# Feed-forward weight staging with four early row slots, later token tiles moved to another buffer, and third-tile work pulled forward

A Trainium2 kernel in raw Bass, reviewed for correctness before it was run.

## The reference

~~~python
import numpy as np
import jax
import jax.numpy as jnp
def _softmax(x, axis=-1):
    return jax.nn.softmax(x, axis=axis)
def _gelu(x):
    return jax.nn.gelu(x, approximate=True)
def _silu(x):
    return jax.nn.silu(x)
def _sigmoid(x):
    return jax.nn.sigmoid(x)
def _layernorm(x, axis=-1, eps=1e-05):
    m = jnp.mean(x, axis=axis, keepdims=True)
    v = jnp.var(x, axis=axis, keepdims=True)
    return (x - m) / jnp.sqrt(v + eps)
def _scatter_add(tgt, idx, src, axis=0):
    return tgt.at[idx].add(src)
def _segment_sum(src, seg, n):
    return jax.ops.segment_sum(src, seg, n)
kernel_name = 'mk_perceiver_d1_seqx_r2_d7e19f'
def setup_inputs(seed: int=0):
    np.random.seed(seed)
    _w = jnp.asarray
    def _rec_inputs():
        import jax
        import jax.numpy as jnp
        _rk = jax.random.key(seed)
        x = -7.109e-05 + 0.9999 * jax.random.normal(jax.random.fold_in(_rk, 1), (64, 32, 2048), jnp.float32)
        _lenS = 32 - jax.random.randint(jax.random.fold_in(_rk, 7), (64,), 0, max(1, 32 // 4) + 1, jnp.int32)
        _lenS2 = 257 - jax.random.randint(jax.random.fold_in(_rk, 8), (64,), 0, max(1, 257 // 4) + 1, jnp.int32)
        _ctx_4096P = jax.random.normal(jax.random.fold_in(_rk, 11), (64, 16, 2048), jnp.float32)
        _ctx_4096c = jax.random.dirichlet(jax.random.fold_in(_rk, 511), 0.3 * jnp.ones((16,), jnp.float32), (64, 257))
        _ctx_4096t = jnp.einsum('bsk,bkd->bsd', _ctx_4096c, _ctx_4096P)
        _ctx_4096t = _ctx_4096t * jax.lax.rsqrt(jnp.mean(jnp.square(_ctx_4096t)) + 1e-12) * 0.953939
        ctx_4096 = -0.00010331 + 0.999899 * (_ctx_4096t + 0.3 * jax.random.normal(jax.random.fold_in(_rk, 611), (64, 257, 2048), jnp.float32))
        return (x, ctx_4096)
    x, ctx_4096 = _rec_inputs()
    def _L0_xattn_setup():
        import jax, jax.numpy as jnp
        import numpy as np
        key = jax.random.key(seed)
        k1, k2 = jax.random.split(key)
        B, Lq, Lk, D = (16, 512, 1024, 2048)
        query = jax.random.normal(k1, (B, Lq, D), dtype=jnp.float32)
        key_t = jax.random.normal(k2, (B, Lk, D), dtype=jnp.float32)
        return {'query': query, 'key': key_t}
    _L0_xattn_all = _L0_xattn_setup()
    _L0_xattn_in = {k: v for k, v in _L0_xattn_all.items() if k in ()}
    del _L0_xattn_all
    def _L0_attn_setup():
        import jax, jax.numpy as jnp
        import numpy as np
        EMB_DIM = 2048
        N_HEADS = 32
        QKV_DIM = EMB_DIM // N_HEADS
        B, S = (4, 2048)
        key = jax.random.key(seed)
        ks = jax.random.split(key, 7)
        std = 1.0 / np.sqrt(EMB_DIM)
        x = jax.random.normal(ks[0], (B, S, EMB_DIM), dtype=jnp.float32)
        Wq = jax.random.normal(ks[1], (EMB_DIM, QKV_DIM, N_HEADS), dtype=jnp.float32) * std
        bq = jnp.zeros((QKV_DIM, N_HEADS), dtype=jnp.float32)
        Wk = jax.random.normal(ks[2], (EMB_DIM, QKV_DIM, 1), dtype=jnp.float32) * std
        bk = jnp.zeros((QKV_DIM, 1), dtype=jnp.float32)
        Wv = jax.random.normal(ks[3], (EMB_DIM, QKV_DIM, 1), dtype=jnp.float32) * std
        bv = jnp.zeros((QKV_DIM, 1), dtype=jnp.float32)
        return {'x': x, 'Wq': Wq, 'bq': bq, 'Wk': Wk, 'bk': bk, 'Wv': Wv, 'bv': bv}
    _L0_attn_all = _L0_attn_setup()
    _L0_attn_in = {k: v for k, v in _L0_attn_all.items() if k in ('Wq', 'bq', 'Wk', 'bk', 'Wv', 'bv')}
    del _L0_attn_all
    def _L0_ffn_setup():
        import jax, jax.numpy as jnp
        import numpy as np
        OUT, IN, GROUP = (2048, 2048, 32)
        NGROUPS = OUT * IN // GROUP
        key = jax.random.key(seed)
        k1, k2, k3, k4 = jax.random.split(key, 4)
        x = jax.random.normal(k1, (4, 1024, IN), dtype=jnp.float32)
        weight_q3 = jax.random.randint(k2, (NGROUPS, GROUP), 0, 8, dtype=jnp.int32)
        ranges = jnp.sort(jax.random.normal(k3, (NGROUPS, 2), dtype=jnp.float32), axis=-1)
        weight_ranges = ranges.astype(jnp.float16)
        bias = jax.random.normal(k4, (OUT,), dtype=jnp.float16)
        return {'x': x, 'weight_q3': weight_q3, 'weight_ranges': weight_ranges, 'bias': bias}
    _L0_ffn_all = _L0_ffn_setup()
    _L0_ffn_in = {k: v for k, v in _L0_ffn_all.items() if k in ('weight_q3', 'weight_ranges', 'bias')}
    del _L0_ffn_all
    return {'x': x, 'ctx_4096': ctx_4096, 'L0_attn_Wq': _L0_attn_in['Wq'], 'L0_attn_bq': _L0_attn_in['bq'], 'L0_attn_Wk': _L0_attn_in['Wk'], 'L0_attn_bk': _L0_attn_in['bk'], 'L0_attn_Wv': _L0_attn_in['Wv'], 'L0_attn_bv': _L0_attn_in['bv'], 'L0_ffn_weight_q3': _L0_ffn_in['weight_q3'], 'L0_ffn_weight_ranges': _L0_ffn_in['weight_ranges'], 'L0_ffn_bias': _L0_ffn_in['bias']}
def reference(x, ctx_4096, L0_attn_Wq, L0_attn_bq, L0_attn_Wk, L0_attn_bk, L0_attn_Wv, L0_attn_bv, L0_ffn_weight_q3, L0_ffn_weight_ranges, L0_ffn_bias):
    import jax
    import jax.numpy as jnp
    def _L0_xattn_ref(query, key):
        import jax, jax.numpy as jnp
        import numpy as np
        a = jnp.einsum('bqd,bkd->bqk', query, key)
        e = jax.nn.softmax(a, axis=-1)
        c = jnp.einsum('bqk,bkd->bqd', e, key)
        return c
    def _L0_attn_ref(x, Wq, bq, Wk, bk, Wv, bv):
        import jax, jax.numpy as jnp
        import numpy as np
        EMB_DIM = 2048
        N_HEADS = 32
        QKV_DIM = EMB_DIM // N_HEADS
        B, S = (4, 2048)
        q = jnp.einsum('bsD,Ddh->bsdh', x, Wq) + bq
        k = (jnp.einsum('bsD,Ddh->bsdh', x, Wk) + bk)[..., 0]
        v = (jnp.einsum('bsD,Ddh->bsdh', x, Wv) + bv)[..., 0]
        qkv_dim = q.shape[-2]
        n_heads = q.shape[-1]
        scale = 1.0 / jnp.sqrt(jnp.asarray(qkv_dim, dtype=q.dtype))
        scores = jnp.einsum('bsdh,bse->bsde', q, k) * scale
        p = jax.nn.softmax(scores, axis=-1)
        o = jnp.einsum('bsde,bse->bsd', p, v)
        out = jnp.broadcast_to(o[..., None], o.shape + (n_heads,))
        return out.reshape(x.shape[:-1] + (qkv_dim * n_heads,))
    def _L0_ffn_ref(x, weight_q3, weight_ranges, bias):
        import jax, jax.numpy as jnp
        import numpy as np
        OUT, IN, GROUP = (2048, 2048, 32)
        NGROUPS = OUT * IN // GROUP
        r = weight_ranges.astype(jnp.float32)
        x_min = r[:, 0:1]
        x_max = r[:, 1:2]
        w = weight_q3.astype(jnp.float32) / 7.0 * (x_max - x_min) + x_min
        w = w.reshape(OUT, IN)
        out = jnp.einsum('bsi,oi->bso', x, w) + bias.astype(jnp.float32)
        return out
    x = x + _L0_xattn_ref(_layernorm(x, axis=-1), ctx_4096)
    x = x + _L0_attn_ref(_layernorm(x, axis=-1), L0_attn_Wq, L0_attn_bq, L0_attn_Wk, L0_attn_bk, L0_attn_Wv, L0_attn_bv)
    x = x + _L0_ffn_ref(_layernorm(x, axis=-1), L0_ffn_weight_q3, L0_ffn_weight_ranges, L0_ffn_bias)
    return x
_drawn_inputs = setup_inputs
def setup_inputs(seed=0):
    import zlib
    import numpy as np
    out = dict(_drawn_inputs(seed))
    spreads = {'L0_attn_bq': (0.0, 0.1), 'L0_attn_bk': (0.0, 0.1), 'L0_attn_bv': (0.0, 0.1)}
    factors = {}
    for name, (base, spread) in spreads.items():
        noise = np.random.default_rng([zlib.crc32(name.encode()), seed]).standard_normal(out[name].shape)
        drawn = base * np.exp(spread * noise) if base else spread * noise
        out[name] = jnp.asarray(drawn.astype(out[name].dtype))
    for name, factor in factors.items():
        out[name] = (out[name] * factor).astype(out[name].dtype)
    return out
~~~

## The kernel before

This version passed the check below.

Parts that the change does not touch are left out, as marked.

~~~python
from contextlib import ExitStack
import concourse.bass as bass
from concourse import mybir
F32 = mybir.dt.float32
F16 = mybir.dt.float16
BF16 = mybir.dt.bfloat16
I32 = mybir.dt.int32
NS = 4
LEVELS = 7.0
ALU = mybir.AluOpType
ACT = mybir.ActivationFunctionType
AX = mybir.AxisListType
P = 128
EPS = 1e-5
LO = 2048.0
class Shared:
    def __init__(self, xa, x2, last, w_nat, xb, w_low_last, prod, w_high_last, xn1T, step_of, least_of, rng,
                 qkv, top, den, num, rden, o, q_rows, ranges, rng_loaded, rows_loaded, range_step, ranges_ready,
                 scaled, w_ready):
        self.xa, self.x2 = xa, x2
        self.last, self.w_nat = last, w_nat
        self.xb, self.w_low_last = xb, w_low_last
        self.prod, self.w_high_last = prod, w_high_last
        self.xn1T, self.step_of, self.least_of, self.rng = xn1T, step_of, least_of, rng
        self.qkv, self.top, self.den, self.num, self.rden, self.o = qkv, top, den, num, rden, o
        self.q_rows, self.ranges = q_rows, ranges
        self.rng_loaded, self.rows_loaded = rng_loaded, rows_loaded
        self.range_step, self.ranges_ready = range_step, ranges_ready
        self.scaled, self.w_ready = scaled, w_ready
def wait(eng, sem, value):
    if isinstance(value, int) and value <= 0:
        return
    eng.wait_ge(sem, value)
# ... lines 34 to 46 left out
def build(nc, x, ctx_kv, Wq, bq, Wk, bk, Wv, bv, q3, ranges, bias, out):
    B, Q, D = x.shape
    K = ctx_kv.shape[1]
    DH, H = Wq.shape[1], Wq.shape[2]
    NB = P // Q
    NT = B // NB
    DC = D // P
    KC = K // P
    DB = D // 512
    CPB = 512 // P
    NW = 3 * DH
    GROUP = q3.shape[1]
    G = D // GROUP
# ... lines 60 to 62 left out
    x2_dram = nc.dram_tensor("x2_scratch", (B * Q, D), F32).ap()
    with ExitStack() as ctx:
        def sb(name, shape, dt):
            return ctx.enter_context(nc.sbuf_tensor(name, shape, dt))
        def sem(name):
            return ctx.enter_context(nc.semaphore(name))
# ... lines 69 to 71 left out
        OT = D // P
        xa = sb("xa", [P, 2, D], F32)
        last = sb("last", [P, 2, D], F32)
        xb = sb("xb", [P, 2, D], F32)
        prod = sb("prod", [P, 2 * D], F32)
        xn1T = sb("xn1T", [P, DC, P], F32)
        steps = xn1T[:].rearrange("p c n -> p (c n)")
        shared = Shared(
            xa=xa, x2=xa,
            last=last, w_nat=last,
            xb=xb, w_low_last=xb[:].rearrange("p a d -> p (a d)").bitcast(F16)
                               .rearrange("p (c n) -> p c n", n=512),
            prod=prod[:].rearrange("p (s q k) -> p s q k", s=NS, k=DH),
            w_high_last=prod[:].bitcast(F16).rearrange("p (c n) -> p c n", n=512),
            xn1T=xn1T,
            step_of=steps[:, 0:OT * G].rearrange("p (t g) -> p t g", g=G),
            least_of=steps[:, OT * G:2 * OT * G].rearrange("p (t g) -> p t g", g=G),
            rng=xa[:, 0, :].bitcast(F16)[:, 0:OT * G * 2].rearrange("p (t g r) -> p t g r", g=G, r=2),
            qkv=sb("qkv", [P, 2, 3 * DH], F32),
            top=sb("top", [P, 2, DH], F32),
            den=sb("den", [P, DH], F32),
            num=sb("num", [P, DH], F32),
            rden=sb("rden", [P, DH], F32),
            o=sb("o", [P, DH], F32),
            q_rows=q3.rearrange("(t p g) r -> t p (g r)", p=P, g=G),
            ranges=ranges.rearrange("(t p g) r -> p t g r", p=P, g=G),
            rng_loaded=sem("rng_loaded"),
            rows_loaded=[sem(f"rows_loaded{n}") for n in range(2)],
            range_step=sem("range_step"),
            ranges_ready=sem("ranges_ready"),
            scaled=sem("scaled"),
            w_ready=sem("w_ready"))
        attention(nc, ident, consts, consts_ready, x_tok, ctx_kv, Wq, bq, Wk, bk, Wv, bv, x2_dram, shared,
                  NT, NB, Q, D, DC, KC, DB, CPB, DH, H, NW, GROUP, G)
        feed_forward(nc, ident, consts, x2_dram, bias, out_tok, shared, NT, D, DC, DB, CPB, DH, H, GROUP, G)
def scale_rows(nc, dve, w, t, GROUP, G):
    dve.wait_ge(w.rows_loaded[t % 2], 16 * (t // 2 + 1))
    nc.vector.tensor_tensor(w.w_nat[:, t % 2, :].rearrange("p (g r) -> p g r", r=GROUP),
                            w.w_nat[:, t % 2, :].bitcast(I32).rearrange("p (g r) -> p g r", r=GROUP),
                            w.step_of[:, t, :].unsqueeze(2).broadcast_to((P, G, GROUP)),
                            ALU.mult).then_inc(w.scaled, 1)
def add_least(nc, pool, w, t, GROUP, G):
    pool.wait_ge(w.scaled, t + 1)
    rows = w.w_nat[:, t % 2, :].rearrange("p (g r) -> p g r", r=GROUP)
    nc.gpsimd.tensor_tensor(rows, rows, w.least_of[:, t, :].unsqueeze(2).broadcast_to((P, G, GROUP)),
                            ALU.add).then_inc(w.w_ready, 1)
def norm_factors(nc, pool, link, stats, factors, consts):
    v, y, a, r, nb = (factors[:, n:n + 1] for n in range(5))
    minus_half, eps, three_halves, minus_one = (consts[:, n:n + 1] for n in range(4))
    link(nc.gpsimd.tensor_tensor(v, stats[:, 1:2], eps, ALU.add))
    link(nc.gpsimd.tensor_tensor(y, v, minus_half, ALU.pow))
    link(nc.gpsimd.tensor_tensor(a, y, y, ALU.mult))
    link(nc.gpsimd.tensor_tensor(a, a, v, ALU.mult))
    link(nc.gpsimd.tensor_tensor(a, a, minus_half, ALU.mult))
    link(nc.gpsimd.tensor_tensor(a, a, three_halves, ALU.add))
    link(nc.gpsimd.tensor_tensor(r, y, a, ALU.mult))
    link(nc.gpsimd.tensor_tensor(a, stats[:, 0:1], r, ALU.mult))
    return nc.gpsimd.tensor_tensor(nb, a, minus_one, ALU.mult)
NORM_LINKS = 8
NORM_CONSTS = (-0.5, EPS, 1.5, -1.0)
CONSTS_READY = 6
def attention(nc, ident, consts, consts_ready, x_tok, ctx_kv, Wq, bq, Wk, bk, Wv, bv, x2_dram, shared,
              NT, NB, Q, D, DC, KC, DB, CPB, DH, H, NW, GROUP, G):
    SCALE = float(DH) ** -0.5
    DS = DH // NS
    K0 = KC * P
    WRING = 3
    XN2_PAIR = 4
    PROJECT_AT = 8
    PV_ORDER = tuple(range(1, DB)) + (0,)
    EXP_AFTER = (1, 3, 5, 7)
    W_EARLY = 3
    with ExitStack() as ctx:
        def sb(name, shape, dt=F32):
            return ctx.enter_context(nc.sbuf_tensor(name, shape, dt))
        def psum(name, shape):
            return ctx.enter_context(nc.psum_tensor(name, shape, F32))
        def sem(name):
            return ctx.enter_context(nc.semaphore(name))
# ... lines 151 to 248 left out
        def _(sp):
            def load_x(i, p, freed=0):
                row0 = at(sp, i * P)
                wait(sp, residual_ready, freed)
                sp.dma_start(xa[:, p, :], x_tok[bass.ds(row0, P), :]).then_inc(x_loaded[p], 16)
            def load_last(i, p):
                batch = [at(sp, i * NB + b) for b in range(NB)]
# ... lines 256 to 277 left out
            def store_x2(m, p):
                row0 = at(sp, m * P)
                wait(sp, x2_ready, m + 1)
                sp.dma_start(x2_dram[bass.ds(row0, P), :], xb[:, p, :]).then_inc(x2_stored[p], 16)
            load_x(0, 0)
            load_first(0, 0)
# ... lines 284 to 298 left out
            sp.wait_ge(residual_ready, NT - 1)
            sp.dma_start(shared.rng, shared.ranges).then_inc(shared.rng_loaded, 16)
            sp.dma_start(last[:, 0, :].bitcast(I32), shared.q_rows[0]).then_inc(shared.rows_loaded[0], 16)
            sp.wait_ge(residual_ready, NT)
            sp.dma_start(last[:, 1, :].bitcast(I32), shared.q_rows[1]).then_inc(shared.rows_loaded[1], 16)
            for p in range(2):
                sp.wait_ge(x2_stored[p], 16 * (NT // 2 - 1))
        @block.tensor
        def _(pe):
            def turn(n, s, blocks):
                wait(pe, bank_emptied[s], n - 1)
                for j, block_in in enumerate(blocks):
                    mm = nc.tensor.transpose(bank[s][:, j * P:(j + 1) * P], block_in, ident[:])
                mm.then_inc(bank_full[s], 1)
            def turn_tokens(n, source):
                for u in range(4):
                    turn(n, u, [source[:, (4 * u + j) * P:(4 * u + j + 1) * P] for j in range(4)])
# ... lines 316 to 387 left out
        def _(act):
# ... lines 389 to 394 left out
            def exp_slice(m, s):
                act.wait_ge(prod_ready, m * NS + (s + 1))
                nc.scalar.activation(prod[:, s], prod[:, s], ACT.Exp, scale=SCALE).then_inc(exp_ready, 1)
            def empty_chunk(i, c):
                wait(act, chunk_scored, i * DC + (c - 3))
# ... lines 400 to 430 left out
        def _(dve):
            def stats1(i, p):
                dve.wait_ge(x_loaded[p], landed(i, p))
                wait(dve, factors1_ready, i)
                for d in range(DB):
                    nc.vector.bn_stats(bn1[:, d], xa[:, p, d * 512:(d + 1) * 512]).then_inc(bn1_step, 1)
                dve.wait_ge(bn1_step, (i + 1) * DB)
                pass_by(dve, dve_passed)
                nc.vector.bn_aggr(mv1[:], bn1[:].rearrange("p d s -> p (d s)")).then_inc(stats1_ready, 1)
            def normalise(i, factors_ready, xn_ready, target, source, factors):
                dve.wait_ge(factors_ready, i + 1)
                nc.vector.tensor_scalar(target, source, factors[:, 3:4], factors[:, 4:5], ALU.mult,
                                        ALU.add).then_inc(xn_ready, 1)
            def qkv_out(i, p):
                q, k = qkv[:, p, 0:DH], qkv[:, p, DH:2 * DH]
                dve.wait_ge(qkv_done, i)
                nc.vector.tensor_tensor(qkv[:, p], qkv_sums[:, 0:NW], bias_qkv[:], ALU.add).then_inc(qkv_read, 1)
                dve.wait_ge(qkv_read, i)
                nc.vector.tensor_reduce(kext[:, 0:1], k, AX.X, ALU.max).then_inc(ext_step, 1)
                nc.vector.tensor_reduce(kext[:, 1:2], k, AX.X, ALU.min).then_inc(ext_step, 1)
                dve.wait_ge(ext_step, i * 2)
                nc.vector.tensor_scalar(qlow[:], q, kext[:, 1:2], None, ALU.mult).then_inc(top_step, 1)
                dve.wait_ge(top_step, i)
                nc.vector.scalar_tensor_tensor(top[:, p], q, kext[:, 0:1], qlow[:],
                                               ALU.mult, ALU.max).then_inc(top_ready, 1)
            def sum_probs(m, s):
                dve.wait_ge(exp_ready, m * NS + (s + 1))
                nc.vector.tensor_reduce(den[:, s * DS:(s + 1) * DS], prod[:, s], AX.X,
                                        ALU.add).then_inc(den_ready, 1)
            def sum_weighted(m, s):
                dve.wait_ge(weighted_ready, m * NS + (s + 1))
                nc.vector.tensor_reduce(num[:, s * DS:(s + 1) * DS], prod[:, s], AX.X,
                                        ALU.add).then_inc(num_ready, 1)
            def finish_self(m):
                dve.wait_ge(den_ready, m * NS + NS)
                nc.vector.reciprocal(rden[:], den[:]).then_inc(rden_step, 1)
                dve.wait_ge(rden_step, m + 1)
                dve.wait_ge(num_ready, m * NS + NS)
                nc.vector.tensor_tensor(o[:], num[:], rden[:], ALU.mult).then_inc(o_ready, 1)
            def sum_heads(c):
                dve.wait_ge(w_loaded[c % WRING], 16 * (c // WRING + 1))
                nc.vector.tensor_reduce(wqkv[:, c, 0:DH],
                                        wstage[c % WRING].rearrange("p (d h) -> p d h", h=H),
                                        AX.X, ALU.add).then_inc(w_summed, 1)
            def score_last(i, p):
                dve.wait_ge(last_loaded[p], i * (8 * NB) + (16 - 8 * p) * NB)
# ... lines 477 to 480 left out
            def tile(i, p):
# ... lines 482 to 500 left out
                if more:
                    dve.wait_ge(bank_full[3], xn2_use(i) if late(i, 1) else xn1_use(i))
                    dve.wait_ge(last_scored, i + 1)
                    normalise(i + 1, factors1_ready, xn1_ready, xn[:], xa[:, 1 - p, :], nf1)
# ... lines 505 to 513 left out
                nc.vector.tensor_scalar(row[:, 1:2], row[:, 0:1], s_last[:, p:p + 1], -1.0, ALU.max,
                                        ALU.mult).then_inc(negmax_ready, 1)
                dve.wait_ge(probs_ready, (i + 1) * 2)
                link(nc.vector.tensor_tensor(row[:, 4:5], row[:, 2:3], row[:, 3:4], ALU.add))
# ... lines 518 to 521 left out
                nc.vector.scalar_tensor_tensor(xb[:, p, :], last[:, p, :], row[:, 6:7], xa[:, p, :], ALU.mult,
                                               ALU.add).then_inc(residual_ready, 1)
                if isinstance(i, int) and i == 1:
                    qkv_out(i, 0)
                dve.wait_ge(residual_ready, i + 1)
                wait(dve, factors2_ready, i)
                for n, d in enumerate(PV_ORDER):
                    part = xb[:, p, d * 512:(d + 1) * 512]
                    dve.wait_ge(pv_filled, i * DB + (n + 1))
                    nc.vector.scalar_tensor_tensor(part, pvb[n % 2][:], row[:, 5:6], part, ALU.mult,
                                                   ALU.add).then_inc(pv_emptied, 1)
                    dve.wait_ge(pv_emptied, i * DB + (n + 1))
                    nc.vector.bn_stats(bn2[:, d], part).then_inc(bn2_step, 1)
                dve.wait_ge(bn2_step, (i + 1) * DB)
                pass_by(dve, dve_passed)
                nc.vector.bn_aggr(mv2[:], bn2[:].rearrange("p d s -> p (d s)")).then_inc(stats2_ready, 1)
                if isinstance(i, int) and i == NT - 1:
# ... lines 539 to 541 left out
                    nc.vector.tensor_scalar(shared.least_of, shared.rng[:, :, :, 0], LO, None,
                                            ALU.mult).then_inc(shared.ranges_ready, 1)
                    dve.wait_ge(shared.range_step, 1)
                    nc.vector.tensor_scalar(shared.step_of, shared.step_of, LO / LEVELS, None,
                                            ALU.mult).then_inc(shared.ranges_ready, 1)
                if more:
                    dve.wait_ge(bank_full[3], xn1_use(i + 1))
                if isinstance(i, int) and i == 0:
                    score_last(1, 1)
                dve.wait_ge(last_scored, i + 2 if more else NT)
                normalise(i, factors2_ready, xn2_ready, xn[:], xb[:, p, :], nf2)
            stats1(0, 0)
# ... lines 554 to 556 left out
            nc.vector.tensor_reduce(bias_qkv[:, 0:DH], xb[:, 0, :].rearrange("p (d h) -> p d h", h=H), AX.X,
                                    ALU.add).then_inc(bias_step, 1)
            dve.wait_ge(bias_step, 1)
            tiles(dve, tile)
# ... lines 561 to 570 left out
        def _(pool):
            def factors(i, step, mv, nf, stats_ready, factors_ready, xn_ready):
                link = chain(pool, step, i * NORM_LINKS)
                pool.wait_ge(stats_ready, i + 1)
                wait(pool, xn_ready, i)
                norm_factors(nc, pool, link, mv, nf, consts).then_inc(factors_ready, 1)
            def product(m, p, s):
                n = m * NS + (s + 1)
                S = prod[:, s]
                nc.gpsimd.tensor_tensor(S, qkv[:, p, s * DS:(s + 1) * DS].unsqueeze(2).broadcast_to((P, DS, DH)),
                                        qkv[:, p, DH:2 * DH].unsqueeze(1).broadcast_to((P, DS, DH)),
                                        ALU.mult).then_inc(outer_step, 1)
                pool.wait_ge(outer_step, n)
                nc.gpsimd.tensor_tensor(S, S, top[:, p, s * DS:(s + 1) * DS].unsqueeze(2)
                                        .broadcast_to((P, DS, DH)), ALU.subtract).then_inc(prod_ready, 1)
            def weigh(m, p, s):
                pool.wait_ge(den_ready, m * NS + (s + 1))
                S = prod[:, s]
                nc.gpsimd.tensor_tensor(S, S, qkv[:, p, 2 * DH:3 * DH].unsqueeze(1).broadcast_to((P, DS, DH)),
                                        ALU.mult).then_inc(weighted_ready, 1)
            def products(m, p, slices):
                pool.wait_ge(top_ready, m + 1)
                for s in slices:
                    product(m, p, s)
            def add_self(m, p):
                pool.wait_ge(o_ready, m + 1)
                rows = xb[:, p, :].rearrange("p (d h) -> p d h", h=H)
                nc.gpsimd.tensor_tensor(rows, rows,
                                        o[:].unsqueeze(2).broadcast_to((P, DH, H)),
                                        ALU.add).then_inc(x2_ready, 1)
            def tile(i, p):
                for s in range(NS):
# ... lines 603 to 607 left out
                factors(i, norm2_step, mv2, nf2, stats2_ready, factors2_ready, xn2_ready)
            nc.gpsimd.memset(ident[:], 0.0).then_inc(consts_ready, 1)
            for n, value in enumerate(NORM_CONSTS):
                nc.gpsimd.memset(consts[:, n:n + 1], value).then_inc(consts_ready, 1)
            pool.wait_ge(consts_ready, CONSTS_READY - 1)
            nc.gpsimd.affine_select(out=ident[:], in_=ident[:], compare_op=ALU.not_equal, fill=1.0, base=0,
# ... lines 614 to 647 left out
def feed_forward(nc, ident, consts, x2_dram, bias, out_tok, shared, NT, D, DC, DB, CPB, DH, H, GROUP, G):
    SCALE = float(DH) ** -0.5
    DS = DH // NS
    SELF_ADDS = (5, 10)
    SELF_PRODUCTS = (5, 6, 7, 8)
    SELF_EXPS = (5, 6, 7, 8)
    SELF_SUMS = {5: (0,), 6: (1,), 7: (2,), 8: (3,), 9: (4, 5, 6, 7)}
    SELF_WEIGHS = {9: (0, 1, 2, 3)}
    SELF_FINISH = 9
    SELF_STORES = (7, 12)
    OT = D // P
    with ExitStack() as ctx:
        def sb(name, shape, dt=F32):
            return ctx.enter_context(nc.sbuf_tensor(name, shape, dt))
        def sem(name):
            return ctx.enter_context(nc.semaphore(name))
        w_high = [sb(f"w_high{d}", [P, DC, 512], F16)[:] for d in range(DB - 1)] + [shared.w_high_last]
        w_low = [sb(f"w_low{d}", [P, DC, 512], F16)[:] for d in range(DB - 1)] + [shared.w_low_last]
        bias_row = sb("bias_row", [P, D], F16)
        xn3 = sb("xn3", [P, D])
        w_nat, x2 = shared.w_nat, shared.x2
        xb, qkv, top, prod = shared.xb, shared.qkv, shared.top, shared.prod
        den, num, rden, o = shared.den, shared.num, shared.rden, shared.o
        x_high = sb("x_high", [P, 2, DC, P], F16)
        x_low = sb("x_low", [P, 2, DC, P], F16)
        x_small = sb("x_small", [P, 2, DC, P], F16)
        bn3 = sb("bn3", [P, DB, 6])
        mv3 = sb("mv3", [P, 2])
        nf3 = sb("nf3", [P, 5])
        bank = [ctx.enter_context(nc.psum_tensor(f"turned{n}", [P, 512], F32)) for n in range(4)]
        y = [ctx.enter_context(nc.psum_tensor(f"y{n}", [P, 512], F32)) for n in range(DB)]
# ... lines 679 to 704 left out
        TPB = CPB
# ... lines 706 to 713 left out
        def landed(i, p):
            return i * 8 + (16 - 8 * p)
        def rows_use(t):
            return t + 1 if t < TPB else t + 3
        def token_use(i):
            return TPB + 1 + i if isinstance(i, int) and i < 2 else i + (OT + 1)
        block = ctx.enter_context(nc.Block())
        @block.sync
        def _(sp):
            def load_x2(i, p, freed=None):
                row0 = at(sp, i * P)
                if freed is not None:
                    sp.wait_ge(*freed)
                sp.dma_start(x2[:, p, :], x2_dram[bass.ds(row0, P), :]).then_inc(x2_loaded[p], 16)
            def store(i, p, count):
                row0 = at(sp, i * P)
                sp.wait_ge(y_emptied, count)
                sp.dma_start(out_tok[bass.ds(row0, P), :], x2[:, p, :]).then_inc(out_stored[p], 16)
            def load_rows(t):
                sp.wait_ge(turned_full[3], rows_use(t - 2))
                sp.dma_start(w_nat[:, t % 2, :].bitcast(I32), shared.q_rows[t]
                             ).then_inc(shared.rows_loaded[t % 2], 16)
            def store_self(m, p):
                sp.wait_ge(self_added, p + 1)
                sp.dma_start(x2_dram[m * P:(m + 1) * P, :], xb[:, p, :]).then_inc(self_stored, 16)
            for p in range(2):
                load_x2(p, p)
            sp.dma_start(bias_row[:], bias.unsqueeze(0).broadcast_to((P, D))).then_inc(bias_loaded, 16)
            for t in range(2, OT):
                load_rows(t)
                if t == SELF_STORES[0]:
                    store_self(NT - 2, 0)
                if t == SELF_STORES[1]:
                    store_self(NT - 1, 1)
            store(0, 0, 2 * DB - 1)
            load_x2(2, 0, freed=(out_stored[0], 16))
            def tile(i, p):
                store(i - 1, 1 - p, i * DB)
                if more(i):
                    load_x2(i + 1, 1 - p, freed=(out_stored[1 - p], landed(i - 1, 1 - p)))
            tiles(sp, tile)
            store(NT - 1, 1, NT * DB)
            for p in range(2):
                sp.wait_ge(out_stored[p], 16 * (NT // 2))
        @block.tensor
        def _(pe):
            def turn(n, s, blocks):
                wait(pe, turned_emptied[s], n - 1)
                for j, block_in in enumerate(blocks):
                    mm = nc.tensor.transpose(bank[s][:, j * P:(j + 1) * P], block_in, ident[:])
                mm.then_inc(turned_full[s], 1)
            def turn_tokens(i):
                pe.wait_ge(xn3_ready, i + 1)
                for u in range(4):
                    turn(token_use(i), u, [xn3[:, (4 * u + j) * P:(4 * u + j + 1) * P] for j in range(4)])
            def turn_rows(t):
                pe.wait_ge(shared.w_ready, t + 1)
                for u in range(4):
                    turn(rows_use(t), u, [w_nat[:, t % 2, (4 * u + j) * P:(4 * u + j + 1) * P] for j in range(4)])
            def product(p, d, bank_of, filled):
                wait(pe, y_emptied, filled - (DB - 1))
                for c in range(DC):
                    nc.tensor.matmul(y[bank_of][:], x_high[:, p, c, :], w_high[d][:, c, :],
                                     start=(c == 0), stop=False)
                    nc.tensor.matmul(y[bank_of][:], x_low[:, p, c, :], w_high[d][:, c, :],
                                     start=False, stop=False)
                    mm = nc.tensor.matmul(y[bank_of][:], x_small[:, p, c, :], w_low[d][:, c, :],
                                          start=False, stop=(c == DC - 1))
                mm.then_inc(y_filled, 1)
            for t in range(TPB):
                turn_rows(t)
            turn_tokens(0)
            turn_tokens(1)
            for d in range(DB):
                for u in range(4):
                    pe.wait_ge(turned_emptied[u], rows_use(TPB * (d + 1) - 1))
                for p in range(2):
                    pe.wait_ge(small_ready, p + 1)
                    product(p, d, (2 * d + p) % DB, 2 * d + p)
                    if d + 1 < DB:
                        turn_rows(TPB * (d + 1) + 2 * p)
                        turn_rows(TPB * (d + 1) + 2 * p + 1)
            turn_tokens(2)
            def tile(i, p):
                pe.wait_ge(small_ready, i + 1)
                for d in range(DB):
                    if d == 2 and more(i):
                        turn_tokens(i + 1)
                    product(p, d, d, i * DB + d)
            tiles(pe, tile)
        @block.scalar
        def _(act):
            def token_high(i, p):
                for u in range(4):
                    act.wait_ge(turned_full[u], token_use(i))
                    nc.scalar.copy(x_high[:, p, 4 * u:4 * u + 4, :].rearrange("p c n -> p (c n)"),
                                   bank[u][:]).then_inc(high_ready, 1)
            def rows_high(t):
                if t == OT - TPB:
                    act.wait_ge(self_totals, NS)
                for u in range(4):
                    act.wait_ge(turned_full[u], rows_use(t))
                    nc.scalar.activation(w_high[t // TPB][:, 4 * u:4 * u + 4, (t % TPB) * P:(t % TPB + 1) * P],
                                         bank[u][:].rearrange("p (c n) -> p c n", n=P), ACT.Copy,
# ... lines 818 to 822 left out
            for t in range(TPB, OT):
                rows_high(t)
                if t in SELF_EXPS:
                    s = SELF_EXPS.index(t)
                    act.wait_ge(self_products, s + 1)
                    nc.scalar.activation(prod[:, s], prod[:, s], ACT.Exp, scale=SCALE).then_inc(self_exps, 1)
            token_high(2, 0)
            def tile(i, p):
                if more(i):
                    token_high(i + 1, 1 - p)
            tiles(act, tile)
        @block.vector
        def _(dve):
            def stats(i, p):
                dve.wait_ge(x2_loaded[p], landed(i, p))
                wait(dve, factors3_ready, i)
                for d in range(DB):
                    nc.vector.bn_stats(bn3[:, d], x2[:, p, d * 512:(d + 1) * 512]).then_inc(bn3_step, 1)
                dve.wait_ge(bn3_step, (i + 1) * DB)
                pass_by(dve, dve_passed3)
                nc.vector.bn_aggr(mv3[:], bn3[:].rearrange("p d s -> p (d s)")).then_inc(stats3_ready, 1)
            def normalise(i, p):
                dve.wait_ge(factors3_ready, i + 1)
                if late(i, 1):
                    dve.wait_ge(turned_full[3], token_use(i - 1) if isinstance(i, int) else i + OT)
                nc.vector.tensor_scalar(xn3[:], x2[:, p, :], nf3[:, 3:4], nf3[:, 4:5], ALU.mult,
                                        ALU.add).then_inc(xn3_ready, 1)
            def token_low(i, p):
                for u in range(4):
                    dve.wait_ge(high_ready, 4 * (token_use(i) - 1) + u + 1 if isinstance(i, int)
                                else i * 4 + (4 * OT + u + 1))
                    part = slice(4 * u, 4 * u + 4)
                    nc.vector.tensor_tensor(x_low[:, p, part, :].rearrange("p c n -> p (c n)"), bank[u][:],
                                            x_high[:, p, part, :].rearrange("p c n -> p (c n)"),
                                            ALU.subtract).then_inc(turned_emptied[u], 1)
                nc.vector.tensor_scalar(x_small[:, p], x_high[:, p], 1.0 / LO, None,
                                        ALU.mult).then_inc(small_ready, 1)
            def rows_low(t):
                if t == OT - TPB:
                    dve.wait_ge(self_stored, 32)
                for u in range(4):
                    part = (slice(None), slice(4 * u, 4 * u + 4), slice((t % TPB) * P, (t % TPB + 1) * P))
                    dve.wait_ge(high_ready, 4 * (rows_use(t) - 1) + u + 1)
                    nc.vector.scalar_tensor_tensor(w_low[t // TPB][part], w_high[t // TPB][part], -LO,
                                                   bank[u][:].rearrange("p (c n) -> p c n", n=P),
                                                   ALU.mult, ALU.add).then_inc(turned_emptied[u], 1)
            def add_residual(p, d, bank_of, filled):
                dve.wait_ge(y_filled, filled)
                part = x2[:, p, d * 512:(d + 1) * 512]
                nc.vector.tensor_tensor(part, y[bank_of][:], part, ALU.add).then_inc(y_emptied, 1)
            def sum_self(s):
                if s < NS:
                    dve.wait_ge(self_exps, s + 1)
                    nc.vector.tensor_reduce(den[:, s * DS:(s + 1) * DS], prod[:, s], AX.X,
                                            ALU.add).then_inc(self_summed, 1)
                else:
                    s -= NS
                    dve.wait_ge(self_weighted, s + 1)
                    nc.vector.tensor_reduce(num[:, s * DS:(s + 1) * DS], prod[:, s], AX.X,
                                            ALU.add).then_inc(self_totals, 1)
            def finish_self():
                dve.wait_ge(self_summed, NS)
                nc.vector.reciprocal(rden[:], den[:]).then_inc(self_rden, 1)
                dve.wait_ge(self_rden, 1)
                dve.wait_ge(self_totals, NS)
                dve.wait_ge(self_added, 1)
                nc.vector.tensor_tensor(o[:], num[:], rden[:], ALU.mult).then_inc(self_ready, 1)
            for t in range(TPB):
                if t > 0:
                    scale_rows(nc, dve, shared, t + 1, GROUP, G)
                rows_low(t)
                if t < 2:
                    stats(t, t)
                    if t == 0:
                        normalise(0, 0)
            token_low(0, 0)
            normalise(1, 1)
            token_low(1, 1)
            for d in range(DB):
                for p in range(2):
                    if d + 1 < DB:
                        for t in (TPB * (d + 1) + 2 * p, TPB * (d + 1) + 2 * p + 1):
                            if t + 1 < OT:
                                scale_rows(nc, dve, shared, t + 1, GROUP, G)
                            rows_low(t)
                            for s in SELF_SUMS.get(t, ()):
                                sum_self(s)
                            if t == SELF_FINISH:
                                finish_self()
                    if d == 0:
                        dve.wait_ge(biased, p + 1)
                    add_residual(p, d, (2 * d + p) % DB, 2 * d + p + 1)
            stats(2, 0)
            normalise(2, 0)
            token_low(2, 0)
            def tile(i, p):
                if more(i):
                    stats(i + 1, 1 - p)
                    normalise(i + 1, 1 - p)
                dve.wait_ge(biased, i + 1)
                for d in range(DB):
                    if d == 2 and more(i):
                        token_low(i + 1, 1 - p)
                    add_residual(p, d, d, i * DB + (d + 1))
            tiles(dve, tile)
        @block.gpsimd
        def _(pool):
            def factors(i):
                link = chain(pool, norm3_step, i * NORM_LINKS)
                pool.wait_ge(stats3_ready, i + 1)
                wait(pool, xn3_ready, i)
                norm_factors(nc, pool, link, mv3, nf3, consts).then_inc(factors3_ready, 1)
            def add_bias(i, p):
                pool.wait_ge(xn3_ready, i + 1)
                nc.gpsimd.tensor_tensor(x2[:, p, :], x2[:, p, :], bias_row[:], ALU.add).then_inc(biased, 1)
            def add_self(p):
                rows = xb[:, p, :].rearrange("p (d h) -> p d h", h=H)
                nc.gpsimd.tensor_tensor(rows, rows, o[:].unsqueeze(2).broadcast_to((P, DH, H)),
                                        ALU.add).then_inc(self_added, 1)
            def product(s):
                S = prod[:, s]
                nc.gpsimd.tensor_tensor(S, qkv[:, 1, s * DS:(s + 1) * DS].unsqueeze(2).broadcast_to((P, DS, DH)),
                                        qkv[:, 1, DH:2 * DH].unsqueeze(1).broadcast_to((P, DS, DH)),
                                        ALU.mult).then_inc(self_step, 1)
                pool.wait_ge(self_step, s + 1)
                nc.gpsimd.tensor_tensor(S, S, top[:, 1, s * DS:(s + 1) * DS].unsqueeze(2)
                                        .broadcast_to((P, DS, DH)), ALU.subtract).then_inc(self_products, 1)
            def weigh(s):
                pool.wait_ge(self_summed, s + 1)
                S = prod[:, s]
                nc.gpsimd.tensor_tensor(S, S, qkv[:, 1, 2 * DH:3 * DH].unsqueeze(1).broadcast_to((P, DS, DH)),
                                        ALU.mult).then_inc(self_weighted, 1)
            add_least(nc, pool, shared, 1, GROUP, G)
            factors(0)
            add_least(nc, pool, shared, 2, GROUP, G)
            factors(1)
            for t in range(3, OT):
                add_least(nc, pool, shared, t, GROUP, G)
                if t == 4:
                    pool.wait_ge(bias_loaded, 16)
                    add_bias(0, 0)
                    add_bias(1, 1)
                if t == SELF_ADDS[0]:
                    add_self(0)
                if t in SELF_PRODUCTS:
                    product(SELF_PRODUCTS.index(t))
                for s in SELF_WEIGHS.get(t, ()):
                    weigh(s)
                if t == SELF_ADDS[1]:
# ... lines 972 to 980 left out
_INS = ["x", "ctx_4096", "L0_attn_Wq", "L0_attn_bq", "L0_attn_Wk", "L0_attn_bk", "L0_attn_Wv", "L0_attn_bv",
        "L0_ffn_weight_q3", "L0_ffn_weight_ranges", "L0_ffn_bias"]
def kernel(**inputs):
# ... lines 984 to 988 left out
    for name in _INS:
        a = np.ascontiguousarray(inputs[name])
        arrays[name] = a
        args.append(nc.dram_tensor(name, a.shape, mybir.dt.from_np(a.dtype), kind="ExternalInput").ap())
    shape = arrays["x"].shape
    out = nc.dram_tensor("out", shape, F32, kind="ExternalOutput").ap()
# ... lines 995 to 997 left out
~~~

## The change

The change deepens the prefetch of quantised weight rows. Row tiles 0 to 7 rotate through four slots, two in `last` and two in the still unused `w_high[2]`, and later tiles rotate through the two slots in `last`. Token tiles 0 and 1 stay in `xa`, while tiles 2 and up use `last` once the rows have left it. Tile 2 can then be loaded, normalised and transposed during the last weight block instead of after it.

~~~diff
--- before.py
+++ after.py
@@ -13,13 +13,13 @@
 P = 128
 EPS = 1e-5
 LO = 2048.0
 class Shared:
-    def __init__(self, xa, x2, last, w_nat, xb, w_low_last, prod, w_high_last, xn1T, step_of, least_of, rng,
+    def __init__(self, xa, x2, last, row_slots, xb, w_low_last, prod, w_high_last, xn1T, step_of, least_of, rng,
                  qkv, top, den, num, rden, o, q_rows, ranges, rng_loaded, rows_loaded, range_step, ranges_ready,
                  scaled, w_ready):
         self.xa, self.x2 = xa, x2
-        self.last, self.w_nat = last, w_nat
+        self.last, self.row_slots = last, row_slots
         self.xb, self.w_low_last = xb, w_low_last
         self.prod, self.w_high_last = prod, w_high_last
         self.xn1T, self.step_of, self.least_of, self.rng = xn1T, step_of, least_of, rng
         self.qkv, self.top, self.den, self.num, self.rden, self.o = qkv, top, den, num, rden, o
@@ -77,9 +77,9 @@
         xn1T = sb("xn1T", [P, DC, P], F32)
         steps = xn1T[:].rearrange("p c n -> p (c n)")
         shared = Shared(
             xa=xa, x2=xa,
-            last=last, w_nat=last,
+            last=last, row_slots=[last[:, n, :] for n in range(2)],
             xb=xb, w_low_last=xb[:].rearrange("p a d -> p (a d)").bitcast(F16)
                                .rearrange("p (c n) -> p c n", n=512),
             prod=prod[:].rearrange("p (s q k) -> p s q k", s=NS, k=DH),
             w_high_last=prod[:].bitcast(F16).rearrange("p (c n) -> p c n", n=512),
@@ -95,25 +95,31 @@
             o=sb("o", [P, DH], F32),
             q_rows=q3.rearrange("(t p g) r -> t p (g r)", p=P, g=G),
             ranges=ranges.rearrange("(t p g) r -> p t g r", p=P, g=G),
             rng_loaded=sem("rng_loaded"),
-            rows_loaded=[sem(f"rows_loaded{n}") for n in range(2)],
+            rows_loaded=[sem(f"rows_loaded{n}") for n in range(4)],
             range_step=sem("range_step"),
             ranges_ready=sem("ranges_ready"),
             scaled=sem("scaled"),
             w_ready=sem("w_ready"))
         attention(nc, ident, consts, consts_ready, x_tok, ctx_kv, Wq, bq, Wk, bk, Wv, bv, x2_dram, shared,
                   NT, NB, Q, D, DC, KC, DB, CPB, DH, H, NW, GROUP, G)
         feed_forward(nc, ident, consts, x2_dram, bias, out_tok, shared, NT, D, DC, DB, CPB, DH, H, GROUP, G)
+EARLY_ROWS = 8
+def row_slot(t):
+    return t % 4 if t < EARLY_ROWS else t % 2
+def rows_landed(t):
+    return 16 * (t // 4 + 1 if t < EARLY_ROWS else (t - EARLY_ROWS) // 2 + EARLY_ROWS // 4 + 1)
 def scale_rows(nc, dve, w, t, GROUP, G):
-    dve.wait_ge(w.rows_loaded[t % 2], 16 * (t // 2 + 1))
-    nc.vector.tensor_tensor(w.w_nat[:, t % 2, :].rearrange("p (g r) -> p g r", r=GROUP),
-                            w.w_nat[:, t % 2, :].bitcast(I32).rearrange("p (g r) -> p g r", r=GROUP),
+    rows = w.row_slots[row_slot(t)]
+    dve.wait_ge(w.rows_loaded[row_slot(t)], rows_landed(t))
+    nc.vector.tensor_tensor(rows.rearrange("p (g r) -> p g r", r=GROUP),
+                            rows.bitcast(I32).rearrange("p (g r) -> p g r", r=GROUP),
                             w.step_of[:, t, :].unsqueeze(2).broadcast_to((P, G, GROUP)),
                             ALU.mult).then_inc(w.scaled, 1)
 def add_least(nc, pool, w, t, GROUP, G):
     pool.wait_ge(w.scaled, t + 1)
-    rows = w.w_nat[:, t % 2, :].rearrange("p (g r) -> p g r", r=GROUP)
+    rows = w.row_slots[row_slot(t)].rearrange("p (g r) -> p g r", r=GROUP)
     nc.gpsimd.tensor_tensor(rows, rows, w.least_of[:, t, :].unsqueeze(2).broadcast_to((P, G, GROUP)),
                             ALU.add).then_inc(w.w_ready, 1)
 def norm_factors(nc, pool, link, stats, factors, consts):
     v, y, a, r, nb = (factors[:, n:n + 1] for n in range(5))
@@ -664,9 +670,13 @@
         w_high = [sb(f"w_high{d}", [P, DC, 512], F16)[:] for d in range(DB - 1)] + [shared.w_high_last]
         w_low = [sb(f"w_low{d}", [P, DC, 512], F16)[:] for d in range(DB - 1)] + [shared.w_low_last]
         bias_row = sb("bias_row", [P, D], F16)
         xn3 = sb("xn3", [P, D])
-        w_nat, x2 = shared.w_nat, shared.x2
+        spare = w_high[2].rearrange("p c n -> p (c n)").bitcast(F32)
+        shared.row_slots += [spare[:, n * D:(n + 1) * D] for n in range(2)]
+        row_slots = shared.row_slots
+        def x2(i, p):
+            return shared.x2[:, p, :] if isinstance(i, int) and i < 2 else shared.last[:, p, :]
         xb, qkv, top, prod = shared.xb, shared.qkv, shared.top, shared.prod
         den, num, rden, o = shared.den, shared.num, shared.rden, shared.o
         x_high = sb("x_high", [P, 2, DC, P], F16)
         x_low = sb("x_low", [P, 2, DC, P], F16)
@@ -723,37 +733,40 @@
             def load_x2(i, p, freed=None):
                 row0 = at(sp, i * P)
                 if freed is not None:
                     sp.wait_ge(*freed)
-                sp.dma_start(x2[:, p, :], x2_dram[bass.ds(row0, P), :]).then_inc(x2_loaded[p], 16)
+                sp.dma_start(x2(i, p), x2_dram[bass.ds(row0, P), :]).then_inc(x2_loaded[p], 16)
             def store(i, p, count):
                 row0 = at(sp, i * P)
                 sp.wait_ge(y_emptied, count)
-                sp.dma_start(out_tok[bass.ds(row0, P), :], x2[:, p, :]).then_inc(out_stored[p], 16)
+                sp.dma_start(out_tok[bass.ds(row0, P), :], x2(i, p)).then_inc(out_stored[p], 16)
             def load_rows(t):
-                sp.wait_ge(turned_full[3], rows_use(t - 2))
-                sp.dma_start(w_nat[:, t % 2, :].bitcast(I32), shared.q_rows[t]
-                             ).then_inc(shared.rows_loaded[t % 2], 16)
+                if t >= 4:
+                    sp.wait_ge(turned_full[3], rows_use(t - (4 if t < EARLY_ROWS + 2 else 2)))
+                sp.dma_start(row_slots[row_slot(t)].bitcast(I32), shared.q_rows[t]
+                             ).then_inc(shared.rows_loaded[row_slot(t)], 16)
             def store_self(m, p):
                 sp.wait_ge(self_added, p + 1)
                 sp.dma_start(x2_dram[m * P:(m + 1) * P, :], xb[:, p, :]).then_inc(self_stored, 16)
-            for p in range(2):
-                load_x2(p, p)
+            load_rows(2)
+            load_x2(0, 0)
+            load_rows(3)
+            load_x2(1, 1)
             sp.dma_start(bias_row[:], bias.unsqueeze(0).broadcast_to((P, D))).then_inc(bias_loaded, 16)
-            for t in range(2, OT):
+            for t in range(4, OT):
                 load_rows(t)
                 if t == SELF_STORES[0]:
                     store_self(NT - 2, 0)
                 if t == SELF_STORES[1]:
                     store_self(NT - 1, 1)
+            load_x2(2, 0, freed=(turned_full[3], rows_use(OT - 2)))
             store(0, 0, 2 * DB - 1)
-            load_x2(2, 0, freed=(out_stored[0], 16))
+            store(1, 1, 2 * DB)
             def tile(i, p):
-                store(i - 1, 1 - p, i * DB)
                 if more(i):
                     load_x2(i + 1, 1 - p, freed=(out_stored[1 - p], landed(i - 1, 1 - p)))
+                store(i, p, (i + 1) * DB)
             tiles(sp, tile)
-            store(NT - 1, 1, NT * DB)
             for p in range(2):
                 sp.wait_ge(out_stored[p], 16 * (NT // 2))
         @block.tensor
         def _(pe):
@@ -768,9 +781,9 @@
                     turn(token_use(i), u, [xn3[:, (4 * u + j) * P:(4 * u + j + 1) * P] for j in range(4)])
             def turn_rows(t):
                 pe.wait_ge(shared.w_ready, t + 1)
                 for u in range(4):
-                    turn(rows_use(t), u, [w_nat[:, t % 2, (4 * u + j) * P:(4 * u + j + 1) * P] for j in range(4)])
+                    turn(rows_use(t), u, [row_slots[row_slot(t)][:, (4 * u + j) * P:(4 * u + j + 1) * P] for j in range(4)])
             def product(p, d, bank_of, filled):
                 wait(pe, y_emptied, filled - (DB - 1))
                 for c in range(DC):
                     nc.tensor.matmul(y[bank_of][:], x_high[:, p, c, :], w_high[d][:, c, :],
@@ -789,12 +802,13 @@
                     pe.wait_ge(turned_emptied[u], rows_use(TPB * (d + 1) - 1))
                 for p in range(2):
                     pe.wait_ge(small_ready, p + 1)
                     product(p, d, (2 * d + p) % DB, 2 * d + p)
+                    if d == DB - 1 and p == 0:
+                        turn_tokens(2)
                     if d + 1 < DB:
                         turn_rows(TPB * (d + 1) + 2 * p)
                         turn_rows(TPB * (d + 1) + 2 * p + 1)
-            turn_tokens(2)
             def tile(i, p):
                 pe.wait_ge(small_ready, i + 1)
                 for d in range(DB):
                     if d == 2 and more(i):
@@ -836,17 +850,17 @@
             def stats(i, p):
                 dve.wait_ge(x2_loaded[p], landed(i, p))
                 wait(dve, factors3_ready, i)
                 for d in range(DB):
-                    nc.vector.bn_stats(bn3[:, d], x2[:, p, d * 512:(d + 1) * 512]).then_inc(bn3_step, 1)
+                    nc.vector.bn_stats(bn3[:, d], x2(i, p)[:, d * 512:(d + 1) * 512]).then_inc(bn3_step, 1)
                 dve.wait_ge(bn3_step, (i + 1) * DB)
                 pass_by(dve, dve_passed3)
                 nc.vector.bn_aggr(mv3[:], bn3[:].rearrange("p d s -> p (d s)")).then_inc(stats3_ready, 1)
             def normalise(i, p):
                 dve.wait_ge(factors3_ready, i + 1)
                 if late(i, 1):
                     dve.wait_ge(turned_full[3], token_use(i - 1) if isinstance(i, int) else i + OT)
-                nc.vector.tensor_scalar(xn3[:], x2[:, p, :], nf3[:, 3:4], nf3[:, 4:5], ALU.mult,
+                nc.vector.tensor_scalar(xn3[:], x2(i, p), nf3[:, 3:4], nf3[:, 4:5], ALU.mult,
                                         ALU.add).then_inc(xn3_ready, 1)
             def token_low(i, p):
                 for u in range(4):
                     dve.wait_ge(high_ready, 4 * (token_use(i) - 1) + u + 1 if isinstance(i, int)
@@ -865,11 +879,11 @@
                     dve.wait_ge(high_ready, 4 * (rows_use(t) - 1) + u + 1)
                     nc.vector.scalar_tensor_tensor(w_low[t // TPB][part], w_high[t // TPB][part], -LO,
                                                    bank[u][:].rearrange("p (c n) -> p c n", n=P),
                                                    ALU.mult, ALU.add).then_inc(turned_emptied[u], 1)
-            def add_residual(p, d, bank_of, filled):
+            def add_residual(i, p, d, bank_of, filled):
                 dve.wait_ge(y_filled, filled)
-                part = x2[:, p, d * 512:(d + 1) * 512]
+                part = x2(i, p)[:, d * 512:(d + 1) * 512]
                 nc.vector.tensor_tensor(part, y[bank_of][:], part, ALU.add).then_inc(y_emptied, 1)
             def sum_self(s):
                 if s < NS:
                     dve.wait_ge(self_exps, s + 1)
@@ -886,16 +900,18 @@
                 dve.wait_ge(self_rden, 1)
                 dve.wait_ge(self_totals, NS)
                 dve.wait_ge(self_added, 1)
                 nc.vector.tensor_tensor(o[:], num[:], rden[:], ALU.mult).then_inc(self_ready, 1)
-            for t in range(TPB):
-                if t > 0:
-                    scale_rows(nc, dve, shared, t + 1, GROUP, G)
-                rows_low(t)
-                if t < 2:
-                    stats(t, t)
-                    if t == 0:
-                        normalise(0, 0)
+            rows_low(0)
+            scale_rows(nc, dve, shared, 2, GROUP, G)
+            rows_low(1)
+            scale_rows(nc, dve, shared, 3, GROUP, G)
+            stats(0, 0)
+            rows_low(2)
+            normalise(0, 0)
+            scale_rows(nc, dve, shared, 4, GROUP, G)
+            rows_low(3)
+            stats(1, 1)
             token_low(0, 0)
             normalise(1, 1)
             token_low(1, 1)
             for d in range(DB):
@@ -910,21 +926,23 @@
                             if t == SELF_FINISH:
                                 finish_self()
                     if d == 0:
                         dve.wait_ge(biased, p + 1)
-                    add_residual(p, d, (2 * d + p) % DB, 2 * d + p + 1)
-            stats(2, 0)
-            normalise(2, 0)
-            token_low(2, 0)
+                    if d == DB - 1 and p == 0:
+                        stats(2, 0)
+                        normalise(2, 0)
+                    if d == DB - 1 and p == 1:
+                        token_low(2, 0)
+                    add_residual(p, p, d, (2 * d + p) % DB, 2 * d + p + 1)
             def tile(i, p):
                 if more(i):
                     stats(i + 1, 1 - p)
                     normalise(i + 1, 1 - p)
                 dve.wait_ge(biased, i + 1)
                 for d in range(DB):
                     if d == 2 and more(i):
                         token_low(i + 1, 1 - p)
-                    add_residual(p, d, d, i * DB + (d + 1))
+                    add_residual(i, p, d, d, i * DB + (d + 1))
             tiles(dve, tile)
         @block.gpsimd
         def _(pool):
             def factors(i):
@@ -933,9 +951,9 @@
                 wait(pool, xn3_ready, i)
                 norm_factors(nc, pool, link, mv3, nf3, consts).then_inc(factors3_ready, 1)
             def add_bias(i, p):
                 pool.wait_ge(xn3_ready, i + 1)
-                nc.gpsimd.tensor_tensor(x2[:, p, :], x2[:, p, :], bias_row[:], ALU.add).then_inc(biased, 1)
+                nc.gpsimd.tensor_tensor(x2(i, p), x2(i, p), bias_row[:], ALU.add).then_inc(biased, 1)
             def add_self(p):
                 rows = xb[:, p, :].rearrange("p (d h) -> p d h", h=H)
                 nc.gpsimd.tensor_tensor(rows, rows, o[:].unsqueeze(2).broadcast_to((P, DH, H)),
                                         ALU.add).then_inc(self_added, 1)
@@ -952,14 +970,15 @@
                 S = prod[:, s]
                 nc.gpsimd.tensor_tensor(S, S, qkv[:, 1, 2 * DH:3 * DH].unsqueeze(1).broadcast_to((P, DS, DH)),
                                         ALU.mult).then_inc(self_weighted, 1)
             add_least(nc, pool, shared, 1, GROUP, G)
+            add_least(nc, pool, shared, 2, GROUP, G)
+            add_least(nc, pool, shared, 3, GROUP, G)
             factors(0)
-            add_least(nc, pool, shared, 2, GROUP, G)
-            factors(1)
-            for t in range(3, OT):
+            for t in range(4, OT):
                 add_least(nc, pool, shared, t, GROUP, G)
                 if t == 4:
+                    factors(1)
                     pool.wait_ge(bias_loaded, 16)
                     add_bias(0, 0)
                     add_bias(1, 1)
                 if t == SELF_ADDS[0]:
~~~

## The check

The check is the build for the chip, then a run in the instruction-level simulator with its race detector on. The run must end, and the outputs must be finite and agree with the reference within bounds. The ways it can end:

A. it passes
B. a data race: two accesses to the same memory (SBUF, PSUM or DRAM) that nothing orders, a PSUM bank conflict among them
C. a semaphore race: a wait that different increments can meet, or an increment or clear that is not ordered with a wait and can change what the wait sees
D. deadlock or hang: instructions wait on each other for ever, whether the build finds the cycle, the simulator stops, or the run times out
E. NaN or inf turns up in an output or on the way
F. wrong values: finite, but they differ from the reference by more than the check allows
G. a read of memory that was never written or still holds another tile's data, or an access out of bounds
H. the build refuses the kernel: no space, an operand or instruction that the hardware rules do not allow, or a check of the builder such as low-precision accumulation
I. the chip stops the program with an error

## The review, before the run

Sizes: NT = 16, OT = 16, DB = 4, TPB = 4, D = 2048. `w_high[2]` holds 8192 F16 per partition, exactly two F32 rows of 2048, so `spare` stays inside it.

**Row semaphores.** Slot 0 takes t = 0, 4, 8, 10, 12, 14, and `rows_landed` gives 16, 32, 48, 64, 80, 96. Slot 1 takes 1, 5, 9, 11, 13, 15 with the same values. Slots 2 and 3 take 2, 6 and 3, 7 with 16, 32. Each reload follows the DVE wait on the earlier load, through `scaled`, `w_ready` and `turned_full`.

**Row slot reuse.** `load_rows` waits on `rows_use(t - 4)` for t = 4..9. The previous occupants of 8 and 9 are 4 and 5, so this is right. From 10 on it waits on t - 2, also right. PE works in order, so bank 3's increment covers all four groups of the row tile.

**Loads of rows 2 and 3.** They write `w_high[2]` with no wait, over memory that attention used. The old code loaded `bias_row`, and `xa` over `rng`, at the same point without a wait. SP's visible tail waits do not cover the DVE read of `rng`, so the block boundary must already order this.

**`w_high[2]` turning into weights.** The first ACT write is `rows_high(8)`, which waits for `turned_full[u]` at `rows_use(8)` = 11. By PE order, rows 6 and 7 have been transposed, and the DMA, DVE and Pool writes to those slots precede that. Rows from 8 on use only `last`.

**Startup order.** DVE scales 2, 3, 4 in order, so `scaled` still matches t + 1. Pool adds 1, 2, 3, then runs `factors(0)`; both `scale_rows(3)` and `stats(0, 0)` come before DVE needs `normalise(0, 0)`. `factors(1)` follows `add_least(4)`, whose scaling DVE does before `stats(1, 1)`. `load_rows(4)` needs only `turned_full[3]` at 1. No cycle.

**Tile 2 into `last[:, 0]`.** The load waits for `rows_use(14)` = 17, the last row tile in slot 0. DVE waits `landed(2, 0)` = 32 on `x2_loaded[0]`, met by two loads. Tile 3 goes into `last[:, 1]` after `out_stored[1]` reaches 16. That follows `y_emptied` = 8, hence `turn_rows(15)`.

**Tile 2 ahead of the last residuals.** PE runs `product(0, 3)`, `turn_tokens(2)`, `product(1, 3)`. DVE runs `stats`, `normalise`, residual 7, `token_low(2, 0)`, residual 8. `normalise` needs Pool's `factors(2)`, whose call is in lines left out; the visible body needs `xn3_ready` 2 and `stats3_ready` 3. The transposes use count 19 and need 18 emptied, which `rows_low(15)` gives. `x_high[:, 0]` is overwritten only after those transposes, so after its last product. The `y` banks keep their counts.

**Output stores.** The sequence is store 1, load 3, store 2, load 4, as before. Nothing waits for `out_stored[0]` at 16 any more, so stores 0 and 2 may overlap. The next wait is 32, the full sum of both, and no later store on that semaphore precedes it. `self_stored` already used two stores with one wait of 32. `xa` is never rewritten, so store 0 has no overwrite hazard. The final waits of 128 match eight stores per parity.

**DRAM.** Row block 2 of `x2_dram` was stored in attention under the `x2_stored` waits. Blocks 14 and 15 are loaded long after `rows_low(12)` waited for `self_stored` at 32.

**Aliases and numerics.** `x2(i, p)` picks the same buffer in load, stats, normalise, bias, residual and store. A loop variable is never below 2, so it correctly takes `last`. The arithmetic is unchanged. SBUF use does not grow, and there are only two more semaphores.

**Least trust:** the overlay of `w_high[2]` at block entry, then the F16-to-F32 `bitcast`, which goes to a wider type where the other shown ones narrow or keep the width.

Chances: A 86%, B 5%, C 2%, D 3%, E 0.5%, F 1%, G 0.5%, H 1.5%, I 0.5%.

Forecast: A

## The result

The version passed the check.

## An earlier try

An earlier version of this change gave wrong values:

~~~text
output 0 (64, 32, 2048): relative error 1.094e+01 (under 2e-2 is asked for); farthest at (7, 24, 61): -8824.0 for 38.461551666259766
~~~

From that version to this one:

~~~diff
--- before.py
+++ after.py
@@ -754,24 +754,24 @@
             sp.dma_start(bias_row[:], bias.unsqueeze(0).broadcast_to((P, D))).then_inc(bias_loaded, 16)
             for t in range(4, OT):
                 load_rows(t)
                 if t == SELF_STORES[0]:
                     store_self(NT - 2, 0)
                 if t == SELF_STORES[1]:
                     store_self(NT - 1, 1)
             load_x2(2, 0, freed=(turned_full[3], rows_use(OT - 2)))
             store(0, 0, 2 * DB - 1)
+            store(1, 1, 2 * DB)
             def tile(i, p):
-                store(i - 1, 1 - p, i * DB)
                 if more(i):
                     load_x2(i + 1, 1 - p, freed=(out_stored[1 - p], landed(i - 1, 1 - p)))
+                store(i, p, (i + 1) * DB)
             tiles(sp, tile)
-            store(NT - 1, 1, NT * DB)
             for p in range(2):
                 sp.wait_ge(out_stored[p], 16 * (NT // 2))
         @block.tensor
         def _(pe):
             def turn(n, s, blocks):
                 wait(pe, turned_emptied[s], n - 1)
                 for j, block_in in enumerate(blocks):
                     mm = nc.tensor.transpose(bank[s][:, j * P:(j + 1) * P], block_in, ident[:])
                 mm.then_inc(turned_full[s], 1)
~~~

## Why

**Which buffer a token tile lives in.** `x2(i, p)` chooses while the program is being built: `return shared.x2[:, p, :] if isinstance(i, int) and i < 2 else shared.last[:, p, :]`. Only Python integers below 2 give `xa`; any loop expression gives `last`, whatever value it takes at run time.

The earlier try decides this place. Its `tile` held `store(i - 1, 1 - p, i * DB)`. If `i` is a loop value that starts at 2, its first trip stores tile 1 with `i - 1`, which is not an integer. The DMA then reads `last[:, 1, :]`, while tile 1's result is in `xa[:, 1, :]`.

The error report fits. The farthest error is at batch 7. `NB` is 128 // 32 = 4, so batches 4 to 7 are tile 1. The value −8824.0 is 2048 × −1103/256, exactly `LO` times a number that fp16 can hold. That is what a scaled weight with q3 = 0 looks like, and by the slot map row tile 15 was the last occupant of `last[:, 1]`.

The passing version issues `store(1, 1, 2 * DB)` with integers, and the loop calls `store(i, p, (i + 1) * DB)`. No `i - 1` reaches `x2` any more. The `i - 1` left in `landed(i - 1, 1 - p)` is plain arithmetic.

**Order on SP.** Tile 2 is loaded before `store(0, 0, 2 * DB - 1)`. That store waits for `y_emptied` 7, and on DVE `stats(2, 0)` stands before the seventh `add_residual`. With the load behind the store, SP would wait for residual 7 and DVE for the load: a hang (not run). In the loop, `load_x2(i + 1, ...)` likewise precedes `store(i, ...)`, because DVE runs `stats(i + 1, 1 - p)` before tile i's residuals.

**Reuse of `last`.** Tile 2's load waits for `rows_use(OT - 2)` = 17 on `turned_full[3]`, so row tile 14 has been transposed out of slot 0. Tile 3's load into slot 1 waits for `out_stored[1]` at `landed(1, 1)` = 16. Tile 1's store itself waits for `y_emptied` 8, whose last product follows `turn_rows(15)` on PE.

**Row slots.** Rows 4 to 9 wait on t − 4 and later rows on t − 2. Row 8 takes slot 0 from row 4, and row 10 takes it from row 8. Had the t − 4 range included row 10, it would have waited only for row 6 and could have overwritten row 8 (not run). `rows_landed` gives 16, 32, 48, 64, 80, 96 for slots 0 and 1, one step per load.

**The loan of `w_high[2]`.** Rows 2, 3, 6 and 7 use it. ACT first writes weights there in `rows_high(8)`, after `turned_full[u]` reaches 11, and PE transposes rows 6 and 7 before that.

**Startup.** DVE traces `scale_rows` for row 3 before `stats(0, 0)`, and Pool runs `add_least` for row 3 before `factors(0)`. With that scaling behind `normalise(0, 0)`, DVE would wait for Pool's factors and Pool for `scaled` 4 (not run).

**Not settled.** The body of `tiles` is among the lines left out, so its start at 2 as a loop value is inferred from the error. What orders attention's last use of the memory under `w_high[2]` before the loads of rows 2 and 3 is not shown either; on this point the pass shows that the race detector reported nothing.

## On a chip

No run on a chip is shown, so timing and the accuracy of the fp16 split there are open. Stores of tiles 0 and 2 can share `out_stored[0]` while both are in flight; the next wait on that semaphore is for their full sum of 32, which the Trainium skill's page "DMA: Bandwidth & Descriptors" supports, since an intermediate count does not say which bytes have landed.

## The review in hindsight

The forecast was right. The step that decided it was: "`x2(i, p)` picks the same buffer in load, stats, normalise, bias, residual and store. A loop variable is never below 2, so it correctly takes `last`." The earlier try failed at exactly this choice.

The conclusion holds for this code, but the reason given is incomplete. The sentence speaks of the loop variable, but `x2` receives whatever expression the caller passes. The removed line `store(i - 1, 1 - p, i * DB)` passed `i - 1`, which is 1 on a trip where the variable is 2. The review recorded the new SP sequence as "as before" and did not say that moving the first store out of the loop is what makes the alias claim true.

"Least trust" went to the overlay of `w_high[2]` and its `bitcast`. Neither is where the shown failure lay; the buffer choice by Python type deserved that place. The slot counts and the ordering of the third tile were worked out with numbers and hold.

## What to carry to other kernels

When a helper picks a buffer with a test such as `isinstance(i, int)`, list every argument expression that reaches it, offsets like `i - 1` included, and evaluate each on the first trip of the loop. When tiles begin to live in different buffers, the tile carried across the peel boundary needs a call that resolves to its own buffer, here one with integers. When loads and stores share one queue, check that no store queued ahead of a load waits for work that itself needs that load.
